# A change to a kernel

A Trainium2 kernel in raw Bass. Each change is traced through the code before it is run; then its result is given, and at the end why.

## The inputs

The reference program's inputs, by name, type and shape:

~~~text
x: float32 [32, 256, 256]
ctx_1024: float32 [32, 256, 256]
g_xattn: float32 [1]
g_ffn: float32 [1]
L0_xattn_Wq: float32 [256, 1024]
L0_xattn_Wkv: float32 [256, 2048]
L0_xattn_Wout: float32 [1024, 256]
L0_xattn_bout: float32 [256]
L0_ffn_ln1_g: float32 [256]
L0_ffn_ln1_b: float32 [256]
L0_ffn_w1: float32 [1024, 256]
L0_ffn_b1: float32 [1024]
L0_ffn_ln2_g: float32 [1024]
L0_ffn_ln2_b: float32 [1024]
L0_ffn_w2: float32 [256, 1024]
L0_ffn_b2: float32 [256]
~~~

## The kernel

This version passes the check below. Parts that the changes do not touch are left out, as marked.

~~~python
from contextlib import ExitStack
import concourse.bass as bass
from concourse import mybir
F32 = mybir.dt.float32
BF16 = mybir.dt.bfloat16
F16 = mybir.dt.float16
ALU = mybir.AluOpType
ACT = mybir.ActivationFunctionType
AX = mybir.AxisListType
P = 128
D = 256
H = 1024
KD = D // P
KH = H // P
T = 4
TOKENS = 32 * 256
S = TOKENS // (P * T)
LN_EPS = 1e-5
QEPS = 1e-5
QMAX = 127.0
ROUND = 1.5 * 2.0 ** 23
TINY = 2.0 ** -24
NPART = 3
NPROD = NPART * NPART
VEC = 4 * H // P
KINDS = 6
ROWS = 64
SETS = 6
def wait(engine, sem, value):
    if value > 0:
        engine.wait_ge(sem, value)
def live(k):
    return 0 <= k < S
def block_kernel(nc, x, ctx_in, g_x, g_f, Wkv, Wout, bout, ln1_g, ln1_b, w1, b1, ln2_g, ln2_b, w2, b2,
# ... lines 35 to 40 left out
    with stack:
        def sb(name, shape, dt=F32):
            return stack.enter_context(nc.sbuf_tensor(name, shape, dt))
        def sem(name):
            return stack.enter_context(nc.semaphore(name))
# ... lines 46 to 53 left out
        w2T = sb("w2T", [P, KH, D], F16)
# ... lines 55 to 58 left out
        deq = sb("deq", [P, 2])
        deq_inv = sb("deq_inv", [P, 2])
# ... lines 61 to 67 left out
        b2_rows = sb("b2_rows", [P, 2 * D], BF16)
        b1_rows = sb("b1_rows", [P, 2, H], BF16)
# ... lines 70 to 73 left out
        x1 = sb("x1", [P, SETS, T, D])
        res = sb("res", [P, 2, T, D])
        h1 = sb("h1", [P, T, D])
# ... lines 77 to 79 left out
        junk = sb("junk", [P, 2, H], BF16)
        y = sb("y", [P, 2, T, H])
        q2 = sb("q2", [P, T, H], F16)
        q2T = sb("q2T", [P, T, KH, P], F16)
        bn = sb("bn", [P, T, 6])
        gap1 = sb("gap1", [P, T])
        mean1 = sb("mean1", [P, T])
        usum = sb("usum", [P, T])
# ... lines 88 to 107 stand in the diff
        wv_raw, wout_raw = lend(u, 0, KD), lend(u, 1, KH)
        w1_raw, w2_raw = lend(y[:, 1, :, :], 0, KH), lend(y[:, 1, :, :], 1, KD)
        wvT = lend(y[:, 0, :, :], 0, KH)
        slot_a, slot_b, slot_c = [stack.enter_context(nc.psum_tensor(n, [P, 1024], F32))
                                  for n in ("slot_a", "slot_b", "slot_c")]
        bank_q = stack.enter_context(nc.psum_tensor("bank_q", [P, 512], F32))
        bank_f = stack.enter_context(nc.psum_tensor("bank_f", [P, 512], F32))
        parts_q = parts[:, :, 0:KINDS * NPROD].rearrange("p t (q j) -> p t q j", q=KINDS)
        stat_t = stat[:, :, :].rearrange("p q t -> p t q")
        wv_in, wout_in, w1_in, w2_in = sem("wv_in"), sem("wout_in"), sem("w1_in"), sem("w2_in")
        gates_in, vec_in = sem("gates_in"), sem("vec_in")
        g1_in, g2_in = sem("g1_in"), sem("g2_in")
        parts_out, rows_in, bout_in = sem("parts_out"), sem("rows_in"), sem("bout_in")
        consts, rows_zero, vec_zero = sem("consts"), sem("rows_zero"), sem("vec_zero")
        wv_turned, wv_copied = sem("wv_turned"), sem("wv_copied")
        wvo_done, wvo_copied = sem("wvo_done"), sem("wvo_copied")
        tanh_done = sem("tanh_done")
        prep = sem("prep")
        vec_split = sem("vec_split")
        wabs_done, wsum_done = sem("wabs_done"), sem("wsum_done")
        wscaled = sem("wscaled")
        wround_steps, wround_done = sem("wround_steps"), sem("wround_done")
        wT_done, wT_copied = sem("wT_done"), sem("wT_copied")
        x_loaded = [sem("x_loaded0"), sem("x_loaded1")]
        c_loaded = [sem("c_loaded0"), sem("c_loaded1")]
        stored = [sem("stored0"), sem("stored1")]
        q1T_in = sem("q1T_in")
        q2T_in = [sem(f"q2T_in{t}") for t in range(T)]
        ctxT_done, ctxT_copied = sem("ctxT_done"), sem("ctxT_copied")
        attn_done, x1_done = sem("attn_done"), sem("x1_done")
        bn_done, join_steps, var1_done = sem("bn_done"), sem("join_steps"), sem("var1_done")
        var2_done, rstd_done, std_done = sem("var2_done"), sem("rstd_done"), sem("std_done")
# ... lines 140 to 159 stand in the diff
        block = stack.enter_context(nc.Block())
        @block.sync
        def _(sp):
# ... lines 163 to 165 left out
            def load_x(k):
                wait(sp, x1_done, 2 * (k - 1))
                sp.dma_start(x_in[:, k % 2, :], x_v[k]).then_inc(x_loaded[k % 2], 16)
            def turn_first(k):
                wait(sp, q1_done, k + 1)
                wait(sp, hid_done, T * k)
                sp.dma_start_transpose(q1T[:, :, :], q1[:, :, :].rearrange("p t d -> p (t d)")) \
                    .then_inc(q1T_in, 16)
            def turn_second(k, t):
                wait(sp, q2_done, T * k + t + 1)
                wait(sp, ffn_done, T * (k - 1) + t + 1)
                sp.dma_start_transpose(q2T[:, t, :, :], q2[:, t, :]).then_inc(q2T_in[t], 16)
            def store(k, h):
                cols = slice(h * T * D // 2, (h + 1) * T * D // 2)
                wait(sp, final_done, T * k + 2 * h + 2)
# ... lines 181 to 228 left out
            sp.wait_ge(stored[0], 16 * S)
            sp.wait_ge(stored[1], 16 * S)
        @block.gpsimd
        def _(pool):
            nc.gpsimd.memset(vec[:, :], 0.0).then_inc(vec_zero, 1)
            nc.gpsimd.memset(ident_f[:, :], 0.0).then_inc(consts, 1)
            nc.gpsimd.memset(ones_f[:, :], 1.0).then_inc(consts, 1)
            pool.wait_ge(consts, 2)
            nc.gpsimd.affine_select(out=ident_f[:, :], in_=ident_f[:, :], compare_op=ALU.not_equal,
                                    fill=1.0, base=0, pattern=[[-1, P]], channel_multiplier=1) \
                .then_inc(consts, 1)
            pool.wait_ge(consts, 3)
            nc.gpsimd.tensor_copy(ident_b[:, :], ident_f[:, :]).then_inc(consts, 1)
            nc.gpsimd.memset(ones_b[:, :], 1.0).then_inc(consts, 1)
            nc.gpsimd.memset(bout_rows[:, :], 0.0).then_inc(rows_zero, 1)
            nc.gpsimd.memset(half_neg[:, :, :], -0.5).then_inc(consts, 1)
# ... lines 245 to 261 stand in the diff
                def gain_first(k):
                    wait(pool, x1_done, 2 * k + 2)
                    wait(pool, q1_done, k)
                    nc.gpsimd.tensor_tensor(
                        h1[:, :, :], x1[:, k % SETS, :, :],
                        g1_bc[:, :].unsqueeze(1).to_broadcast([P, T, D]), ALU.mult) \
                        .then_inc(gain1_done, 1)
                def gain(k, t):
                    wait(pool, q2_done, T * (k - 2) + t + 1)
# ... lines 271 to 278 stand in the diff
                        two = slice(2 * h, 2 * h + 2)
                        pool.wait_ge(x1_done, h + 1)
                        op = nc.gpsimd.tensor_tensor(
                            h1[:, two, :], x1[:, 0, two, :],
                            g1_bc[:, :].unsqueeze(1).to_broadcast([P, 2, D]), ALU.mult)
                    op.then_inc(gain1_done, 1)
# ... lines 285 to 300 stand in the diff
                body(i)
        @block.scalar
        def _(act):
            act.wait_ge(vec_zero, 1)
            at = 0
            for v in (b1, ln2_g, ln2_b, bout, ln1_g, ln1_b, b2):
                act.dma_start(vec[at:at + v.shape[0] // VEC, :],
                              v.rearrange("(p n) -> p n", n=VEC)).then_inc(vec_in, 16)
                at += v.shape[0] // VEC
            act.dma_start(tg[:, 0:1], g_x.rearrange("(a n) -> a n", a=1).to_broadcast([P, 1])) \
                .then_inc(gates_in, 16)
            act.dma_start(tg[:, 1:2], g_f.rearrange("(a n) -> a n", a=1).to_broadcast([P, 1])) \
                .then_inc(gates_in, 16)
            for n, slot in enumerate((slot_a, slot_b)):
                act.wait_ge(wv_turned, n + 1)
                nc.scalar.copy(wvT[:, 4 * n:4 * n + 4, :].rearrange("p k d -> p (k d)"), slot[:, :]) \
                    .then_inc(wv_copied, 1)
# ... lines 318 to 324 stand in the diff
                half = slice(512 * h, 512 * (h + 1))
                wait(act, ctxT_done, 2 * k + h + 1)
                wait(act, attn_done, 2 * (k - 1) + h + 1)
                nc.scalar.copy(ctxT[:, half], bank_q[:, :]).then_inc(ctxT_copied, 1)
            take_context(0, 0)
            take_context(0, 1)
            act.wait_ge(wvo_done, 1)
            nc.scalar.copy(wvo[:, :, :].rearrange("p k d -> p (k d)"), slot_c[:, 0:KD * D]) \
                .then_inc(wvo_copied, 1)
            def weight_copy(w, n):
                dst = w1T[:, n, :] if w == 0 else \
                    w2T[:, 4 * n:4 * n + 4, :].rearrange("p k d -> p (k d)")
                act.wait_ge(wT_done, 2 * w + n + 1)
                nc.scalar.activation(dst, (slot_a, slot_b)[n][:, :], ACT.Copy, bias=-ROUND) \
                    .then_inc(wT_copied, 1)
# ... lines 340 to 363 stand in the diff
                    wait(act, gain2_done, T * (i - 1) + t + 1)
# ... lines 365 to 371 stand in the diff
                    wait(act, square_done, T * i + t - 1)
                    nc.scalar.activation(junk[:, t % 2, :], u[:, t, :], ACT.Square, scale=-float(H),
                                         bias=usum[:, t:t + 1], accum_out=usq[:, t:t + 1]) \
                        .then_inc(square_done, 1)
# ... lines 376 to 392 left out
                if i == 0:
                    take_context(2, 0)
                    take_rows()
# ... lines 396 to 409 stand in the diff
                if live(i + 3) and i > 0:
                    take_context(i + 3, 0)
                if live(i):
                    gelu(1)
                    square(1)
                    gelu(2)
# ... lines 416 to 426 stand in the diff
        def _(dve):
            dve.wait_ge(vec_in, 16 * 7)
            nc.vector.tensor_copy(vec_parts[:, 0, :], vec[:, :]).then_inc(prep, 1)
            dve.wait_ge(prep, 1)
            nc.vector.tensor_tensor(vec_rest[:, :], vec[:, :], vec_parts[:, 0, :], ALU.subtract) \
# ... lines 432 to 435 left out
            nc.vector.tensor_tensor(vec_rest[:, :], vec_rest[:, :], vec_parts[:, 1, :],
                                    ALU.subtract).then_inc(prep, 1)
# ... lines 438 to 441 left out
            def sum_weights(w):
                dve.wait_ge((w1_in, w2_in)[w], 16)
                nc.vector.tensor_reduce(wsum[:, w:w + 1], raw(w), AX.X, ALU.add,
                                        apply_absolute_value=True).then_inc(wabs_done, 1)
            def scale_weights(w):
                one = slice(w, w + 1)
                base = 4 + 2 * w
# ... lines 449 to 451 left out
                dve.wait_ge(prep, base + 1)
                nc.vector.reciprocal(wscale[:, one], wmean[:, one]).then_inc(prep, 1)
                dve.wait_ge(prep, base + 2)
# ... lines 455 to 460 left out
                nc.vector.tensor_scalar(deq_inv[:, one], wscale[:, one], QMAX * TINY, None, ALU.mult) \
                    .then_inc(wscaled, 1)
            def round_weights(w, n):
                if n == 0:
                    dve.wait_ge(prep, 6 + 2 * w)
                    nc.vector.tensor_scalar(raw(w), raw(w), wscale[:, w:w + 1], ROUND, ALU.mult,
                                            ALU.add).then_inc(wround_steps, 1)
                else:
                    dve.wait_ge(wround_steps, w + 1)
# ... lines 470 to 502 stand in the diff
                        wait(dve, x_loaded[k % 2], 16 * (k // 2 + 1))
                    nc.vector.scalar_tensor_tensor(
                        out=x1[:, k % SETS, 2 * h:2 * h + 2, :].rearrange("p t d -> p (t d)"),
                        in0=attention_bank(k, h), scalar=tg[:, 0:1],
                        in1=x_in[:, k % 2, 512 * h:512 * (h + 1)], op0=ALU.mult, op1=ALU.add) \
                        .then_inc(x1_done, 1)
                def statistics(k, t):
                    if t % 2 == 0:
                        wait(dve, x1_done, 2 * k + t // 2 + 1)
                        wait(dve, join_steps, 3 * k)
# ... lines 513 to 515 left out
                def join(k, n):
                    if n == 0:
                        wait(dve, bn_done, k + 1)
                        wait(dve, std_done, i + 2)
                        wait(dve, split_steps, split_count(i))
                        nc.vector.tensor_tensor(mean1[:, :], bn[:, :, 1], bn[:, :, 4], ALU.add)
                        nc.vector.tensor_tensor(gap1[:, :], bn[:, :, 1], bn[:, :, 4], ALU.subtract)
                        nc.vector.tensor_tensor(var[:, 0, :], bn[:, :, 2], bn[:, :, 5], ALU.add) \
                            .then_inc(join_steps, 1)
                    elif n == 1:
                        wait(dve, join_steps, 3 * k + 1)
                        nc.vector.tensor_scalar(stat[:, 0, :], mean1[:, :], -0.5, None, ALU.mult)
                        nc.vector.tensor_tensor(gap1[:, :], gap1[:, :], gap1[:, :], ALU.mult) \
                            .then_inc(join_steps, 1)
                    elif n == 2:
                        wait(dve, join_steps, 3 * k + 2)
                        nc.vector.scalar_tensor_tensor(
                            out=var[:, 0, :], in0=gap1[:, :], scalar=D / 4.0, in1=var[:, 0, :],
                            op0=ALU.mult, op1=ALU.add).then_inc(join_steps, 1)
                    else:
                        wait(dve, join_steps, 3 * k + 3)
                        nc.vector.tensor_scalar(var[:, 0, :], var[:, 0, :], (1.0 + LN_EPS) / D,
                                                LN_EPS * LN_EPS, ALU.mult, ALU.add) \
                            .then_inc(var1_done, 1)
                def shift_first(k):
                    wait(dve, gain1_done, k + 1)
                    wait(dve, shift1_done, k + 1)
# ... lines 543 to 577 stand in the diff
                    wait(dve, gain2_done, T * k + t + 1)
# ... lines 579 to 620 stand in the diff
                    if t == 0:
# ... lines 622 to 628 stand in the diff
                    scale_weights(0)
                    round_weights(0, 0)
# ... lines 631 to 634 left out
                if i == -2:
# ... lines 636 to 642 left out
                        join(0, n)
                    scale_weights(1)
# ... lines 645 to 660 stand in the diff
                    for n in range(4):
# ... lines 662 to 673 stand in the diff
                    residual(2, 1)
                    statistics(2, 2)
# ... lines 676 to 748 stand in the diff
                    for k in range(KD):
                        turned = nc.tensor.transpose(
                            slot[:, m * D + k * P:m * D + (k + 1) * P],
                            wv_raw[:, k, (4 * n + m) * P:(4 * n + m + 1) * P], ident_f[:, :])
                turned.then_inc(wv_turned, 1)
# ... lines 754 to 760 stand in the diff
                    c = h * T * KD // 2 + b
                    turned = nc.tensor.transpose(bank_q[:, b * P:(b + 1) * P],
                                                 c_in[:, k % 2, c * P:(c + 1) * P],
                                                 ident_f[:, :])
                turned.then_inc(ctxT_done, 1)
            turn_context(0, 0)
# ... lines 767 to 778 left out
            def turn_weights(w, n):
# ... lines 780 to 782 left out
                slot = (slot_a, slot_b)[n]
# ... lines 784 to 789 left out
            turn_context(0, 1)
            sum_weights(0)
            combine(1).then_inc(wvo_done, 1)
            def body(i):
                def attention(k, h):
# ... lines 795 to 801 stand in the diff
                        acc = attention_bank(k, h)[:, (t % 2) * D:(t % 2 + 1) * D]
                        nc.tensor.matmul(acc, ones_b[:, :], bout_rows[:, :], start=True, stop=False)
                        for j in range(KD):
                            b = t * KD + j
                            product = nc.tensor.matmul(acc, ctxT[:, b * P:(b + 1) * P], wvo[:, j, :],
                                                       start=False, stop=(j == KD - 1))
                    product.then_inc(attn_done, 1)
                def turn_rows():
                    wait(pe, split_steps, split_count(i))
                    wait(pe, h1_done, min(i + 1, S))
                    wait(pe, y_done, T * (i - 1))
                    for a in range(2):
                        turned = nc.tensor.transpose(
                            slot_c[:, a * P // 2:(a + 1) * P // 2].bitcast(BF16),
                            parts[:, 2 * a:2 * a + 2, :].rearrange("p t r -> p (t r)"),
                            ident_b[:, :])
                    turned.then_inc(rows_done, 1)
                def correction(k, t):
# ... lines 820 to 826 stand in the diff
                def shift_first(k):
# ... lines 828 to 834 stand in the diff
                    slot = (slot_a, slot_b)[t % 2]
# ... lines 836 to 863 stand in the diff
                    attention(0, 0)
                    attention(0, 1)
                    sum_weights(1)
                    return
                if i == -2:
                    turn_context(1, 0)
# ... lines 870 to 873 left out
                if i == -1:
# ... lines 875 to 878 left out
                    pe.wait_ge(wscaled, 2)
# ... lines 880 to 885 left out
                if i == 0:
                    turn_rows()
                    pe.wait_ge(wT_copied, 4)
                    hidden(0)
                    shift_first(1)
                    hidden(1)
                    attention(2, 0)
                    attention(2, 1)
                    hidden(2)
                    turn_context(3, 0)
# ... lines 896 to 910 stand in the diff
                    correction(i - 1, 1)
                if live(i):
                    hidden(1)
                if live(i - 1):
# ... lines 915 to 934 stand in the diff
        'L0_ffn_ln1_g', 'L0_ffn_ln1_b', 'L0_ffn_w1', 'L0_ffn_b1', 'L0_ffn_ln2_g', 'L0_ffn_ln2_b',
        'L0_ffn_w2', 'L0_ffn_b2']
def kernel(**inputs):
# ... lines 938 to 948 left out
    shape = inputs['x'].shape
# ... lines 950 to 953 left out
~~~

## The check

Each version is built for the chip and then run in the instruction-level simulator with its race detector on. The run must end, and the outputs must be finite and agree with the reference within bounds. A version can fail by a data race, a semaphore race, a deadlock, NaN or inf, wrong values, a read of memory that it has not written, or a refusal by the build. The simulator fills memory that was never written with NaN and refuses most reads of bytes that still belong to an earlier tile.

## Change 1, to the kernel above

~~~diff
--- before.py
+++ after.py
@@ -88,20 +88,15 @@
         usq = sb("usq", [P, T])
         var = sb("var", [P, 2, T])
         rstd = sb("rstd", [P, 2, 2, T])
-        amax1 = sb("amax1", [P, T])
-        amax1_g = sb("amax1_g", [P, T])
-        amax1_inv = sb("amax1_inv", [P, T])
-        s1 = sb("s1", [P, T])
-        d1 = sb("d1", [P, 2, T])
-        amax2 = sb("amax2", [P, T])
-        amax2_g = sb("amax2_g", [P, T])
-        amax2_inv = sb("amax2_inv", [P, T])
-        s2 = sb("s2", [P, T])
-        d2 = sb("d2", [P, 2, T])
+        amax = sb("amax", [P, 2, T])
+        amax_g = sb("amax_g", [P, 2, T])
+        amax_inv = sb("amax_inv", [P, 2, T])
+        scale = sb("scale", [P, 2, T])
+        d12 = sb("d12", [P, 2, 2, T])
         stat = sb("stat", [P, KINDS, T])
         rest = sb("rest", [P, T, KINDS])
         parts = sb("parts", [P, T, ROWS], BF16)
-        rows = sb("rows", [P, 2, P], BF16)
+        rows = sb("rows", [P, 2, 2, P], BF16)
         def lend(buffer, half, blocks):
             return buffer[:, 2 * half:2 * half + 2, :].rearrange("p t n -> p (t n)") \
                 .rearrange("p (k n) -> p k n", k=blocks)
@@ -140,20 +135,22 @@
         split_steps = sem("split_steps")
         rows_done, rows_copied = sem("rows_done"), sem("rows_copied")
         gain1_done, shift1_done, h1_done = sem("gain1_done"), sem("shift1_done"), sem("h1_done")
-        first_steps, first_ready = sem("first_steps"), sem("first_ready")
+        amax1_done = sem("amax1_done")
+        scale_steps, scales_ready = sem("scale_steps"), sem("scales_ready")
         q1_done = sem("q1_done")
         hid_done, gelu_done, square_done = sem("hid_done"), sem("gelu_done"), sem("square_done")
         gain2_done, corr_done, y_done = sem("gain2_done"), sem("corr_done"), sem("y_done")
         amax2_done = sem("amax2_done")
-        second_steps, second_ready = sem("second_steps"), sem("second_ready")
         q2_done = sem("q2_done")
         ffn_done, final_done = sem("ffn_done"), sem("final_done")
         def attention_bank(k, h):
-            if h == 1 and k < 3:
+            if h == 0:
+                return bank_q[:, :]
+            if k < 3:
                 return slot_c[:, 512:1024] if k == 0 else bank_f[:, :]
-            return bank_q[:, :]
-        def second_count(k, pair):
-            return k + 1 if k < S - 1 else k + 1 + pair
+            return slot_b[:, 0:512]
+        def scales_after(i):
+            return i + 2 if i < S else S + 3
         bodies = range(-3, S + 2)
         def split_count(i):
             return 5 * (i + 2)
@@ -245,17 +242,18 @@
             nc.gpsimd.memset(parts[:, :, :], 0.0).then_inc(consts, 1)
             nc.gpsimd.memset(stat[:, :, :], 0.0).then_inc(consts, 1)
             nc.gpsimd.memset(var[:, :, :], 1.0).then_inc(consts, 1)
+            nc.gpsimd.memset(amax[:, :, :], 1.0).then_inc(consts, 1)
             nc.gpsimd.memset(ln1_rows[:, :].bitcast(F32), 0.0).then_inc(rows_zero, 1)
             nc.gpsimd.memset(b2_rows[:, :].bitcast(F32), 0.0).then_inc(rows_zero, 1)
             nc.gpsimd.memset(b1_rows[:, :, :].bitcast(F32), 0.0).then_inc(rows_zero, 1)
             nc.gpsimd.memset(ln2_rows[:, :, :].bitcast(F32), 0.0).then_inc(rows_zero, 1)
-            pool.wait_ge(consts, 9)
+            pool.wait_ge(consts, 10)
             def body(i):
                 def root(j):
                     wait(pool, var1_done, min(j + 2, S))
                     wait(pool, var2_done, j)
-                    wait(pool, first_ready, min(j, S))
-                    wait(pool, second_ready, j - 2)
+                    wait(pool, std_done, j + 1)
+                    wait(pool, scales_ready, scales_after(j - 2))
                     nc.gpsimd.tensor_tensor(rstd[:, j % 2, :, :], var[:, :, :], half_neg[:, :, :],
                                             ALU.pow) \
                         .then_inc(rstd_done, 1)
@@ -271,8 +269,42 @@
                     wait(pool, gelu_done, T * k + t + 1)
                     nc.gpsimd.tensor_tensor(y[:, k % 2, t, :], u[:, t, :], g2_bc[:, :],
                                             ALU.mult).then_inc(gain2_done, 1)
+                def variance(k):
+                    wait(pool, square_done, T * k + T)
+                    wait(pool, std_done, i + 2)
+                    wait(pool, split_steps, split_count(i))
+                    nc.gpsimd.tensor_scalar(stat[:, 2, :], usum[:, :], -1.0 / H, None, ALU.mult)
+                    nc.gpsimd.tensor_scalar(var[:, 1, :], usq[:, :], 1.0 / float(H) ** 3, LN_EPS,
+                                            ALU.mult, ALU.add).then_inc(var2_done, 1)
+                def deviations():
+                    wait(pool, rstd_done, i + 2)
+                    wait(pool, split_steps, split_count(i - 1))
+                    nc.gpsimd.tensor_tensor(stat[:, 1:4:2, :], var[:, :, :], rstd[:, i % 2, :, :],
+                                            ALU.mult).then_inc(std_done, 1)
+                def split(n):
+                    shape = [P, T, KINDS, NPART]
+                    if n == 0:
+                        wait(pool, std_done, min(i + 2, S + 2))
+                        wait(pool, join_steps, 3 * min(i + 2, S))
+                        wait(pool, scales_ready, scales_after(i - 1))
+                        wait(pool, rows_done, i + 1)
+                    else:
+                        wait(pool, split_steps, split_count(i - 1) + n)
+                    if n % 2 == 0:
+                        value = (stat_t, rest[:, :, :], rest[:, :, :])[n // 2]
+                        op = nc.gpsimd.tensor_copy(
+                            parts_q[:, :, :, 3 * (n // 2):3 * (n // 2) + 3],
+                            value.unsqueeze(3).to_broadcast(shape))
+                    else:
+                        value = (stat_t, rest[:, :, :])[n // 2]
+                        op = nc.gpsimd.tensor_tensor(rest[:, :, :], value,
+                                                     parts_q[:, :, :, 3 * (n // 2)], ALU.subtract)
+                    op.then_inc(split_steps, 1)
                 if -1 <= i <= S:
-                    wait(pool, split_steps, split_count(i))
+                    deviations()
+                if -1 <= i <= S + 1:
+                    for n in range(5):
+                        split(n)
                 if i == -2:
                     pool.wait_ge(g1_in, 16)
                     for h in range(2):
@@ -285,16 +317,14 @@
                 if i == 0:
                     pool.wait_ge(g2_in, 16)
                 if live(i - 1):
-                    if i > 1:
-                        gain(i - 1, 2)
                     gain(i - 1, 3)
                 if live(i + 1) and i > -1:
                     gain_first(i + 1)
                 if live(i):
                     gain(i, 0)
                     gain(i, 1)
-                if i == 0:
-                    gain(0, 2)
+                    gain(i, 2)
+                    variance(i)
                 if -1 <= i + 1 <= S:
                     root(i + 1)
             for i in bodies:
@@ -318,7 +348,7 @@
             act.wait_ge(vec_split, 1)
             act.dma_start(parts_dram[:, :].rearrange("j (p n) -> p j n", p=P), vec_parts[:, :, :]) \
                 .then_inc(parts_out, 16)
-            act.wait_ge(consts, 9)
+            act.wait_ge(consts, 10)
             act.wait_ge(gates_in, 32)
             nc.scalar.activation(tg[:, :], tg[:, :], ACT.Tanh).then_inc(tanh_done, 1)
             def take_context(k, h):
@@ -340,24 +370,24 @@
             def body(i):
                 def quantise_first(k, t):
                     if t == 0:
-                        wait(act, first_ready, k + 1)
+                        wait(act, scales_ready, scales_after(k - 1))
                         wait(act, q1T_in, 16 * k)
                     op = nc.scalar.activation(q1[:, t, :], h1[:, t, :], ACT.Copy,
-                                              scale=s1[:, t:t + 1])
+                                              scale=scale[:, 0, t:t + 1])
                     if t == T - 1:
                         op.then_inc(q1_done, 1)
                 def quantise(k, t):
-                    wait(act, second_ready, second_count(k, t // 2))
+                    wait(act, scales_ready, k + 3 + (t // 2 if k == S - 1 else 0))
                     wait(act, q2T_in[t], 16 * k)
                     nc.scalar.activation(q2[:, t, :], y[:, k % 2, t, :], ACT.Copy,
-                                         scale=s2[:, t:t + 1]).then_inc(q2_done, 1)
+                                         scale=scale[:, 1, t:t + 1]).then_inc(q2_done, 1)
                 def take_rows():
                     wait(act, rows_done, i + 2)
-                    wait(act, shift1_done, min(i + 1, S))
-                    wait(act, corr_done, T * (i - 1))
-                    wait(act, hid_done, T * min(i, S))
-                    wait(act, ffn_done, T * (i - 2))
-                    nc.scalar.copy(rows[:, :, :].rearrange("p a n -> p (a n)"),
+                    wait(act, shift1_done, min(i, S))
+                    wait(act, corr_done, T * (i - 2))
+                    wait(act, hid_done, T * (i - 1))
+                    wait(act, ffn_done, T * (i - 3))
+                    nc.scalar.copy(rows[:, i % 2, :, :].rearrange("p a n -> p (a n)"),
                                    slot_c[:, 0:P].bitcast(BF16)).then_inc(rows_copied, 1)
                 def gelu(t):
                     wait(act, hid_done, T * i + t + 1)
@@ -365,7 +395,7 @@
                     if t == 0:
                         wait(act, var2_done, i)
                     nc.scalar.activation(u[:, t, :], (slot_a, slot_b)[t % 2][:, :], ACT.Gelu,
-                                         scale=d1[:, i % 2, t:t + 1], accum_out=usum[:, t:t + 1]) \
+                                         scale=d12[:, (i - 1) % 2, 0, t:t + 1], accum_out=usum[:, t:t + 1]) \
                         .then_inc(gelu_done, 1)
                 def square(t):
                     wait(act, gelu_done, T * i + t + 1)
@@ -396,14 +426,16 @@
                     take_context(2, 1)
                 if live(i - 2):
                     quantise(i - 2, 0)
+                    if i == S + 1:
+                        quantise(i - 2, 1)
+                        quantise(i - 2, 2)
+                        quantise(i - 2, 3)
+                if i > 0:
+                    take_rows()
+                if live(i - 2) and i <= S:
                     quantise(i - 2, 1)
-                if 0 < i <= S:
-                    take_rows()
-                if live(i - 2):
                     quantise(i - 2, 2)
                     quantise(i - 2, 3)
-                if i == S + 1:
-                    take_rows()
                 if live(i):
                     gelu(0)
                     square(0)
@@ -416,11 +448,13 @@
                     square(2)
                 if i == 0:
                     take_context(3, 0)
+                if live(i + 3) and i > 0:
+                    take_context(i + 3, 1)
                 if live(i):
                     gelu(3)
                     square(3)
-                if live(i + 3) and i > -3:
-                    take_context(i + 3, 1)
+                if i == 0:
+                    take_context(3, 1)
             for i in bodies:
                 body(i)
         @block.vector
@@ -470,33 +504,6 @@
                     nc.vector.tensor_scalar(raw(w), raw(w), ROUND + 1.0, ROUND - 1.0, ALU.min,
                                             ALU.max).then_inc(wround_done, 1)
             def body(i):
-                def deviations():
-                    wait(dve, rstd_done, i + 2)
-                    wait(dve, split_steps, split_count(i - 1))
-                    nc.vector.tensor_tensor(stat[:, 1:4:2, :], var[:, :, :], rstd[:, i % 2, :, :],
-                                            ALU.mult) \
-                        .then_inc(std_done, 1)
-                def split(n):
-                    shape = [P, T, KINDS, NPART]
-                    if n == 0:
-                        wait(dve, std_done, min(i + 2, S + 2))
-                        wait(dve, join_steps, 3 * min(i + 2, S))
-                        wait(dve, first_ready, min(i + 1, S))
-                        wait(dve, second_ready, second_count(i - 2, 1))
-                        wait(dve, var2_done, min(i, S))
-                        wait(dve, rows_done, i + 1)
-                    else:
-                        wait(dve, split_steps, split_count(i - 1) + n)
-                    if n % 2 == 0:
-                        value = (stat_t, rest[:, :, :], rest[:, :, :])[n // 2]
-                        op = nc.vector.tensor_copy(
-                            parts_q[:, :, :, 3 * (n // 2):3 * (n // 2) + 3],
-                            value.unsqueeze(3).to_broadcast(shape))
-                    else:
-                        value = (stat_t, rest[:, :, :])[n // 2]
-                        op = nc.vector.tensor_tensor(rest[:, :, :], value,
-                                                     parts_q[:, :, :, 3 * (n // 2)], ALU.subtract)
-                    op.then_inc(split_steps, 1)
                 def residual(k, h):
                     wait(dve, attn_done, 2 * k + h + 1)
                     if h == 0:
@@ -543,35 +550,10 @@
                     nc.vector.tensor_tensor(h1[:, :, :].rearrange("p t d -> p (t d)"),
                                             h1[:, :, :].rearrange("p t d -> p (t d)"),
                                             slot_c[:, :], ALU.add).then_inc(h1_done, 1)
-                def first(k, n):
-                    if n == 0:
-                        wait(dve, h1_done, k + 1)
-                        nc.vector.tensor_reduce(amax1[:, :], h1[:, :, :], AX.X, ALU.max,
-                                                apply_absolute_value=True).then_inc(first_steps, 1)
-                    elif n == 1:
-                        wait(dve, first_steps, 4 * k + 1)
-                        nc.vector.tensor_tensor(amax1_g[:, :], amax1[:, :], rstd[:, i % 2, 0, :],
-                                                ALU.mult).then_inc(first_steps, 1)
-                    elif n == 2:
-                        wait(dve, first_steps, 4 * k + 2)
-                        nc.vector.tensor_scalar(amax1_g[:, :], amax1_g[:, :], QEPS, None, ALU.max) \
-                            .then_inc(first_steps, 1)
-                    elif n == 3:
-                        wait(dve, first_steps, 4 * k + 3)
-                        nc.vector.reciprocal(amax1_inv[:, :], amax1_g[:, :]).then_inc(first_steps, 1)
-                    else:
-                        wait(dve, first_steps, 4 * k + 4)
-                        wait(dve, gelu_done, T * (k - 1))
-                        wait(dve, q1_done, k)
-                        if k == 0:
-                            dve.wait_ge(wscaled, 1)
-                        nc.vector.tensor_scalar(stat[:, 4, :], amax1_inv[:, :], deq_inv[:, 0:1], None,
-                                                ALU.mult)
-                        nc.vector.tensor_scalar(d1[:, k % 2, :], amax1_g[:, :], deq[:, 0:1], None,
-                                                ALU.mult)
-                        nc.vector.scalar_tensor_tensor(
-                            out=s1[:, :], in0=amax1_inv[:, :], scalar=QMAX * TINY,
-                            in1=rstd[:, i % 2, 0, :], op0=ALU.mult, op1=ALU.mult).then_inc(first_ready, 1)
+                def first_max(k):
+                    wait(dve, h1_done, k + 1)
+                    nc.vector.tensor_reduce(amax[:, 0, :], h1[:, :, :], AX.X, ALU.max,
+                                            apply_absolute_value=True).then_inc(amax1_done, 1)
                 def row(k, t):
                     line = y[:, k % 2, t, :]
                     wait(dve, corr_done, T * k + t + 1)
@@ -579,42 +561,38 @@
                     nc.vector.tensor_tensor(line, line, slot_c[:, :], ALU.add).then_inc(y_done, 1)
                 def row_max(k, t):
                     wait(dve, y_done, T * k + t + 1)
-                    nc.vector.tensor_reduce(amax2[:, t:t + 1], y[:, k % 2, t, :], AX.X, ALU.max,
+                    nc.vector.tensor_reduce(amax[:, 1, t:t + 1], y[:, k % 2, t, :], AX.X, ALU.max,
                                             apply_absolute_value=True).then_inc(amax2_done, 1)
-                def second(k, n, those=slice(0, T)):
-                    base = 4 * (k + those.start // 2)
-                    if n == 0:
-                        wait(dve, amax2_done, T * k + those.stop)
-                        nc.vector.tensor_tensor(amax2_g[:, those], amax2[:, those],
-                                                rstd[:, i % 2, 1, those], ALU.mult).then_inc(second_steps, 1)
-                    elif n == 1:
-                        wait(dve, second_steps, base + 1)
-                        nc.vector.tensor_scalar(amax2_g[:, those], amax2_g[:, those], QEPS, None,
-                                                ALU.max).then_inc(second_steps, 1)
-                    elif n == 2:
-                        wait(dve, second_steps, base + 2)
-                        if k == 0:
-                            dve.wait_ge(wscaled, 2)
-                        nc.vector.reciprocal(amax2_inv[:, those], amax2_g[:, those]) \
-                            .then_inc(second_steps, 1)
-                        nc.vector.tensor_scalar(d2[:, k % 2, those], amax2_g[:, those], deq[:, 1:2],
-                                                None, ALU.mult).then_inc(second_steps, 1)
-                    else:
-                        wait(dve, second_steps, base + 4)
-                        wait(dve, q2_done, T * (k - 1) + those.stop)
-                        nc.vector.tensor_scalar(stat[:, 5, those], amax2_inv[:, those],
-                                                deq_inv[:, 1:2], None, ALU.mult)
-                        nc.vector.scalar_tensor_tensor(
-                            out=s2[:, those], in0=amax2_inv[:, those], scalar=QMAX * TINY,
-                            in1=rstd[:, i % 2, 1, those], op0=ALU.mult, op1=ALU.mult) \
-                            .then_inc(second_ready, 1)
-                def variance(k):
-                    wait(dve, square_done, T * k + T)
-                    wait(dve, std_done, i + 2)
+                def scales(kinds=slice(0, 2), those=slice(0, T)):
+                    shape = [P, kinds.stop - kinds.start, those.stop - those.start]
+                    base = 3 * (i + 1 + (those.start > 0))
+                    one = (slice(None), kinds, those)
+                    power = rstd[:, i % 2, kinds, those]
+                    if kinds.start == 0:
+                        wait(dve, amax1_done, i + 2)
+                    wait(dve, amax2_done, T * (i - 1) + those.stop)
+                    wait(dve, rstd_done, i + 2)
                     wait(dve, split_steps, split_count(i))
-                    nc.vector.tensor_scalar(stat[:, 2, :], usum[:, :], -1.0 / H, None, ALU.mult)
-                    nc.vector.tensor_scalar(var[:, 1, :], usq[:, :], 1.0 / float(H) ** 3, LN_EPS,
-                                            ALU.mult, ALU.add).then_inc(var2_done, 1)
+                    nc.vector.tensor_tensor(amax_g[one], amax[one], power, ALU.mult) \
+                        .then_inc(scale_steps, 1)
+                    wait(dve, scale_steps, base + 1)
+                    nc.vector.tensor_scalar(amax_g[one], amax_g[one], QEPS, None, ALU.max) \
+                        .then_inc(scale_steps, 1)
+                    wait(dve, scale_steps, base + 2)
+                    nc.vector.reciprocal(amax_inv[one], amax_g[one]).then_inc(scale_steps, 1)
+                    wait(dve, gelu_done, T * i)
+                    nc.vector.tensor_tensor(d12[:, i % 2, kinds, those], amax_g[one],
+                                            deq[:, kinds].unsqueeze(2).to_broadcast(shape), ALU.mult)
+                    wait(dve, scale_steps, base + 3)
+                    wait(dve, q1_done, min(i + 1, S))
+                    wait(dve, q2_done, T * (i - 2) + those.stop)
+                    nc.vector.tensor_tensor(stat[:, kinds.start + 4:kinds.stop + 4, those],
+                                            amax_inv[one],
+                                            deq_inv[:, kinds].unsqueeze(2).to_broadcast(shape),
+                                            ALU.mult)
+                    nc.vector.scalar_tensor_tensor(
+                        out=scale[one], in0=amax_inv[one], scalar=QMAX * TINY, in1=power,
+                        op0=ALU.mult, op1=ALU.mult).then_inc(scales_ready, 1)
                 def final(k, t):
                     if t % 2 == 0:
                         wait(dve, ffn_done, T * k + t + 2)
@@ -622,7 +600,7 @@
                         wait(dve, stored[k % 2], 32 * (k // 2))
                     nc.vector.scalar_tensor_tensor(
                         out=res[:, k % 2, t, :], in0=bank_f[:, D * (t % 2):D * (t % 2 + 1)],
-                        scalar=d2[:, k % 2, t:t + 1], in1=x1[:, k % SETS, t, :], op0=ALU.mult,
+                        scalar=d12[:, (k + 1) % 2, 1, t:t + 1], in1=x1[:, k % SETS, t, :], op0=ALU.mult,
                         op1=ALU.add).then_inc(final_done, 1)
                 if i == -3:
                     sum_weights(0)
@@ -645,16 +623,14 @@
                     round_weights(1, 0)
                     return
                 if i == -1:
-                    deviations()
-                    for n in range(5):
-                        split(n)
                     residual(1, 0)
                     statistics(1, 0)
                     statistics(1, 1)
                     round_weights(1, 1)
                     shift_first(0)
-                    for n in range(5):
-                        first(0, n)
+                    first_max(0)
+                    dve.wait_ge(wscaled, 2)
+                    scales()
                     residual(1, 1)
                     statistics(1, 2)
                     statistics(1, 3)
@@ -662,12 +638,9 @@
                         join(1, n)
                     return
                 if i == 0:
-                    deviations()
-                    for n in range(5):
-                        split(n)
                     shift_first(1)
-                    for n in range(5):
-                        first(1, n)
+                    first_max(1)
+                    scales()
                     residual(2, 0)
                     statistics(2, 0)
                     statistics(2, 1)
@@ -676,73 +649,55 @@
                     statistics(2, 3)
                     for n in range(4):
                         join(2, n)
-                    variance(0)
-                    return
-                splitting = i <= S + 1
-                if i <= S:
-                    deviations()
-                if splitting:
-                    split(0)
+                    return
                 if live(i + 2):
                     residual(i + 2, 0)
-                if splitting:
-                    split(1)
-                if live(i + 2):
                     statistics(i + 2, 0)
-                if splitting:
-                    split(2)
-                if live(i + 2):
                     statistics(i + 2, 1)
-                if splitting:
-                    split(3)
-                if live(i - 3):
-                    final(i - 3, 2)
-                if splitting:
-                    split(4)
-                if live(i - 3):
-                    final(i - 3, 3)
-                if live(i + 2):
                     residual(i + 2, 1)
                     statistics(i + 2, 2)
                     statistics(i + 2, 3)
+                if i == S + 2:
+                    final(i - 3, 2)
+                    final(i - 3, 3)
                 if live(i - 1):
                     row(i - 1, 0)
                     row_max(i - 1, 0)
+                    if live(i - 3):
+                        final(i - 3, 2)
+                        final(i - 3, 3)
                     row(i - 1, 1)
                     row_max(i - 1, 1)
                     if i == S:
-                        for n in range(4):
-                            second(i - 1, n, slice(0, 2))
+                        scales(slice(1, 2), slice(0, 2))
                     row(i - 1, 2)
                     row_max(i - 1, 2)
-                if live(i - 1):
                     row(i - 1, 3)
                     row_max(i - 1, 3)
+                if i == S + 1:
+                    final(i - 3, 2)
+                    final(i - 3, 3)
                 if live(i - 2):
                     final(i - 2, 0)
                     final(i - 2, 1)
                 if live(i + 1):
                     shift_first(i + 1)
-                for n in range(4):
-                    if live(i + 2):
+                if live(i + 2):
+                    for n in range(4):
                         join(i + 2, n)
-                if live(i):
-                    variance(i)
                 if live(i + 1):
-                    first(i + 1, 0)
-                for n in range(4):
-                    if i == S:
-                        second(i - 1, n, slice(2, 4))
-                    elif live(i - 1):
-                        second(i - 1, n)
-                    if live(i + 1):
-                        first(i + 1, n + 1)
+                    first_max(i + 1)
+                    scales()
+                if i == S - 1:
+                    scales(slice(1, 2))
+                if i == S:
+                    scales(slice(1, 2), slice(2, 4))
             for i in bodies:
                 body(i)
             body(S + 2)
         @block.tensor
         def _(pe):
-            pe.wait_ge(consts, 9)
+            pe.wait_ge(consts, 10)
             pe.wait_ge(wv_in, 16)
             for n, slot in enumerate((slot_a, slot_b)):
                 for m in range(4):
@@ -754,7 +709,7 @@
             def turn_context(k, h):
                 if h == 0:
                     wait(pe, c_loaded[k % 2], 16 * (k // 2 + 1))
-                    wait(pe, x1_done, 2 * k)
+                    wait(pe, x1_done, 2 * k - 1)
                 else:
                     wait(pe, ctxT_copied, 2 * k + 1)
                 for b in range(T * KD // 2):
@@ -795,7 +750,7 @@
                     if h == 0:
                         wait(pe, ctxT_copied, 2 * k + 2)
                     elif k > 2:
-                        wait(pe, x1_done, 2 * k + 1)
+                        wait(pe, gelu_done, T * (k - 2))
                     else:
                         wait(pe, x1_done, 2 * k)
                     for t in (2 * h, 2 * h + 1):
@@ -820,7 +775,7 @@
                     wait(pe, rows_copied, k + 3)
                     wait(pe, y_done, T * k + t)
                     for n in range(2):
-                        terms = nc.tensor.matmul(slot_c[:, 512 * n:512 * (n + 1)], rows[:, t // 2, :],
+                        terms = nc.tensor.matmul(slot_c[:, 512 * n:512 * (n + 1)], rows[:, (k + 1) % 2, t // 2, :],
                                                  ln2_rows[:, t % 2, 512 * n:512 * (n + 1)],
                                                  start=True, stop=True)
                     terms.then_inc(corr_done, 1)
@@ -828,7 +783,7 @@
                     wait(pe, rows_copied, k + 1)
                     wait(pe, y_done, T * (k - 1))
                     for a in range(2):
-                        terms = nc.tensor.matmul(slot_c[:, 512 * a:512 * (a + 1)], rows[:, a, :],
+                        terms = nc.tensor.matmul(slot_c[:, 512 * a:512 * (a + 1)], rows[:, (k - 1) % 2, a, :],
                                                  ln1_rows[:, :], start=True, stop=True)
                     terms.then_inc(shift1_done, 1)
                 def hidden(t):
@@ -836,28 +791,29 @@
                     if t == 0:
                         wait(pe, q1T_in, 16 * (i + 1))
                         wait(pe, rows_copied, i + 2)
+                    if t == 1 and i > 0:
+                        wait(pe, x1_done, 2 * min(i + 3, S))
                     wait(pe, gelu_done, T * i + t - 1)
                     for n in range(2):
                         half = slice(512 * n, 512 * (n + 1))
-                        nc.tensor.matmul(slot[:, half], rows[:, t // 2, :], b1_rows[:, t % 2, half],
-                                         start=True, stop=False)
+                        nc.tensor.matmul(slot[:, half], rows[:, i % 2, t // 2, :],
+                                         b1_rows[:, t % 2, half], start=True, stop=False)
                         for k in range(KD):
                             product = nc.tensor.matmul(slot[:, half], q1T[:, t * KD + k, :],
                                                        w1T[:, k, half], start=False,
                                                        stop=(k == KD - 1))
                     product.then_inc(hid_done, 1)
-                def second_product(k, pair):
-                    wait(pe, final_done, T * k + 2 * pair)
-                    for t in (2 * pair, 2 * pair + 1):
-                        acc = bank_f[:, (t % 2) * D:(t % 2 + 1) * D]
-                        wait(pe, q2T_in[t], 16 * (k + 1))
-                        for j in range(KH):
-                            nc.tensor.matmul(acc, q2T[:, t, j, :], w2T[:, j, :], start=(j == 0),
-                                             stop=False)
-                        wait(pe, rows_copied, k + 4)
-                        nc.tensor.matmul(acc, rows[:, pair, :],
-                                         b2_rows[:, (t % 2) * D:(t % 2 + 1) * D], start=False,
-                                         stop=True).then_inc(ffn_done, 1)
+                def second_product(k, t):
+                    acc = bank_f[:, D * (t % 2):D * (t % 2 + 1)]
+                    wait(pe, final_done, T * k + 2 * (t // 2))
+                    wait(pe, q2T_in[t], 16 * (k + 1))
+                    for j in range(KH):
+                        nc.tensor.matmul(acc, q2T[:, t, j, :], w2T[:, j, :], start=(j == 0),
+                                         stop=False)
+                    wait(pe, rows_copied, k + 4)
+                    nc.tensor.matmul(acc, rows[:, k % 2, t // 2, :],
+                                     b2_rows[:, D * (t % 2):D * (t % 2 + 1)], start=False,
+                                     stop=True).then_inc(ffn_done, 1)
                 if i == -3:
                     pe.wait_ge(wvo_copied, 1)
                     pe.wait_ge(bout_in, 16)
@@ -896,15 +852,18 @@
                     hidden(3)
                     turn_context(3, 1)
                     attention(3, 0)
-                    return
-                if live(i + 2):
-                    attention(i + 2, 1)
+                    attention(3, 1)
+                    return
+                if live(i + 3):
+                    turn_context(i + 3, 0)
                 if i <= S + 1:
                     turn_rows()
+                if live(i - 3):
+                    second_product(i - 3, 2)
                 if live(i - 1):
                     correction(i - 1, 0)
-                if live(i + 3) and i > -3:
-                    turn_context(i + 3, 0)
+                if live(i - 3):
+                    second_product(i - 3, 3)
                 if live(i):
                     hidden(0)
                 if live(i - 1):
@@ -915,20 +874,23 @@
                     correction(i - 1, 2)
                 if live(i):
                     hidden(2)
+                if live(i + 3):
+                    turn_context(i + 3, 1)
                 if live(i - 1):
                     correction(i - 1, 3)
+                if live(i):
+                    hidden(3)
                 if live(i - 2):
                     second_product(i - 2, 0)
-                if live(i):
-                    hidden(3)
+                    second_product(i - 2, 1)
+                if i == S + 1:
+                    second_product(i - 2, 2)
+                    second_product(i - 2, 3)
                 if live(i + 1):
                     shift_first(i + 1)
-                if live(i + 3) and i > -3:
-                    turn_context(i + 3, 1)
-                if live(i - 2):
-                    second_product(i - 2, 1)
                 if live(i + 3):
                     attention(i + 3, 0)
+                    attention(i + 3, 1)
             for i in bodies:
                 body(i)
 _INS = ['x', 'ctx_1024', 'g_xattn', 'g_ffn', 'L0_xattn_Wkv', 'L0_xattn_Wout', 'L0_xattn_bout',
~~~

### Trace

1. Hunks in order (S = 8192/512 = 16).
- SBUF: `amax1/amax2`, `s1/s2`, `d1/d2` merge into `amax`, `scale`, `d12`; `rows` gains a 2-deep set.
- Semaphores: `first_*`/`second_*` become `amax1_done`, `scale_steps`, `scales_ready`. `attention_bank` sends h=1, k>=3 to `slot_b[:, 0:512]`.
- Pool: a memset of `amax`, `consts` 10, new waits in `root`; `variance`, `deviations`, `split` arrive from Vector; gains move.
- Scalar: new scale waits, looser `take_rows` waits, `d12` in `gelu`, new order.
- Vector: `first`/`second` become `first_max`/`scales`; finals move.
- Tensor: `turn_context` waits 2k-1, `attention` h=1 waits on `gelu_done`, `hidden(1)` waits on `x1_done`, `second_product` is per tile, new order.

2. Do the constants agree? `consts` increments: ident, ones, select, copy, ones_b, half_neg, parts, stat, var, amax = 10. All three changed waits say 10. `amax[:, 1, :]` is read at i=-1 and 0 before any `row_max`; the memset gives 1.0, and `scales` waits `rstd_done`, raised by Pool after its own wait for 10.

3. Does `scales_ready` count right? Body -1 gives 1, body 0 gives 2, body 14 gives 16. Body 15 fails `live(16)` and runs `scales(slice(1, 2))`: 17. Body 16 runs two halves: 18, 19. `scales_after(i)` = i+2 gives 17 at 15, and S+3 = 19 at 16. `quantise_first(k)` waits k+1, which is body k-1. `quantise(13)` waits 16 (body 14), `quantise(14)` waits 17, `quantise(15)` waits 18 or 19. All meet the call that writes their scale.

4. `scale_steps`: base = 3*(i+1), so 0 at -1. Seventeen calls precede body 16, giving 51 = 3*17; the second half uses 54. The three increments and waits per call match. `d12` precedes the last wait and is not incremented, but `scales_ready` on a later instruction of the same in-order engine follows it.

5. Are the parities right? `d12[i%2]` holds kind 0 for tile i+1 and kind 1 for tile i-1. `gelu` in body i+1 reads `(i'-1)%2` = i%2. `final(k)` reads `(k+1)%2` with i = k+1. Overwrites: kind 0 was used by tile i-1's gelu, closed by `wait(dve, gelu_done, T * i)`. Kind 1 belonged to tile i-3, whose finals 2 and 3 now sit earlier in the same Vector body and are covered by the `ffn_done` wait of `final(i-2, 0)`, since `second_product(i-2, 0)` waited `final_done` T*(i-2). At i=16 the early half-call writes columns 0:2, and tile 13's finals 2, 3 precede it.

6. Can `scale[1]` be overwritten under a reader? The wait is `T * (i - 2) + those.stop`; with stop 4 it is T*(i-1), all of tile i-2. With stop 2 at i=16 it covers tiles 0, 1 of 14, the columns written. `scale[0]` waits `q1_done` i+1. Closed.

7. Pool chain. `root(-1)` in body -2 raises `rstd_done` to 1, and `deviations` at -1 waits 1 and raises `std_done` to 1. `split(0)` waits `std_done` 1, `join_steps` 3, the rest zero. Steps then run 5(i+1)+n. The Trainium skill warns that consecutive Pool instructions are no barrier between cores; here every reader waits on its producer's semaphore or on one raised behind it, and each core reads its own partitions.

8. Does dropping `var2_done` from `split` expose `stat[:, 2, :]`? `variance(i)` writes it, then `var2_done`; `root(i+1)` waits `var2_done` i+1, `deviations` of body i+1 waits that root, and `split` waits `std_done`. Ordered. The old readers of `stat` are closed by `split_steps` in `variance`, `scales` and `deviations`.

9. `rstd[j%2]` overwrite: readers are `deviations(j-2)` and `scales` of body j-2, covered by `std_done` j+1 and `scales_after(j-2)`. For j=16 that is 16, body 14. Good.

10. `rows[i%2]`: `take_rows` in body i replaces body i-2's set. That set fed `shift_first(i-1)` (count i), corrections of tile i-3 (T*(i-2)), hidden of i-2 (T*(i-1)), `second_product(i-4)` (T*(i-3)). The four waits are exactly these. Reader parities: correction `(k+1)%2` with i=k+1, shift `(k-1)%2`, hidden i%2, second product k%2 with i=k+2; its tiles 2, 3 run in body k+3, still before body k+4's copy.

11. `slot_b` as an attention bank. `attention(i+3, 1)` ends body i and waits `gelu_done` T*(i+1), so both slots are drained. `hidden(1)` of the next body waits `x1_done` 2*min(i+3, S), the residual of that data. Body 1 waits 8, after `residual(3, 1)`. `hidden(0)` uses `slot_a`. No bank meeting.

12. `bank_q`: `turn_context(k, 0)` waits 2k-1, which is `residual(k-1, 0)`, the only remaining reader there. Closed, since h=1 has left that bank. `bank_f`: even finals wait `ffn_done` for the pair, and both products of the next pair wait `final_done` for the previous pair. Each column group ends before the next `start` clears the bank's bits.

13. Deadlock, middle trip i=5. Tensor: `turn_context(8, 0)` needs `residual(7, 0)`, first in Vector body 5, fed by body 4's attention. `turn_rows` needs Pool's split, which needs body 4's `scales`. `second_product(2, 2)` needs `final(2, 1)` from Vector body 4. Correction 0 feeds `row(4, 0)`; `second_product(2, 3)` follows, then Vector's `final(2, 2)`. `hidden(1)` needs `residual(7, 1)`, before the rows. `turn_context(8, 1)` needs Scalar's half 0 after `square(0)`. `gelu(3)` follows `take_context(8, 1)`, whose transpose precedes `hidden(3)`. `gelu(3)` also needs `gain(4, 3)`, early in Pool body 5. `second_product(3, 0)` needs `final(2, 3)`. No cycle.

14. Tail. At 17 Tensor runs `second_product(14, 2..3)`, then all of tile 15; `final(15, 0..1)` in Vector 17 release tiles 2, 3, and body 18 runs `final(15, 2..3)`. Scalar's `quantise(15, *)` precedes `take_rows` and needs 19, reached in Vector 16. Pool's split at 17 waits 19. `rows_done` counts reach 19 for `rows_copied` k+4 = 19.

15. Is anything unseen able to close a cycle? The sync order and the context loads are left out. `final(i-3, 2..3)` now follows `turn_context(i+3, 0)`, so a sync queue that stored tile i-3 before loading context i+3 would jam. This cannot be checked from the printed lines.

16. Legality: Pool operands are all SBUF; `deq[:, kinds].unsqueeze(2)` broadcasts to [P, 2, 4] or narrower, and pointer scales stay [P, 1]. `dve.wait_ge(wscaled, 2)` precedes the first read of `deq`. Growth is about 512 bytes for `rows`; the total cannot be formed.

17. Weighing: no fault in printed lines. The riskiest new access is attention in `slot_b`, closed by `wait(pe, x1_done, 2 * min(i + 3, S))` and the `gelu_done` wait. Residual risk is a hang through the unseen sync order. Forecast: a pass.

Verdict before the run: it passes the check (chance of passing: 80 in 100).

### Result

The version passed the check.

## Why change 1 passed

A near version deadlocked:

~~~text
DeadlockException: Deadlock detected!
simulate(): machine quiescent with 5 timeline(s) still parked — deadlock:
  Core 0: PL waits for DVE, DVE waits for PE, PE waits for PL.
  Core 0: PL is stuck at I-1129 (EventSemaphore, just before kernel.py:295): scales_ready (Sem157) is 16 and must be >= 17. DVE I-3257 (TensorScalarPtr, kernel.py:593) would add 1, but comes 15 instructions after I-3231, where DVE is stuck; 1 more instruction would add to it.
[cut]
~~~

From that version to this one:

~~~diff
--- before.py
+++ after.py
@@ -384,5 +384,5 @@
                 def take_rows():
                     wait(act, rows_done, i + 2)
-                    wait(act, shift1_done, i)
+                    wait(act, shift1_done, min(i, S))
                     wait(act, corr_done, T * (i - 2))
                     wait(act, hid_done, T * (i - 1))
@@ -689,4 +689,6 @@
                     first_max(i + 1)
                     scales()
+                if i == S - 1:
+                    scales(slice(1, 2))
                 if i == S:
                     scales(slice(1, 2), slice(2, 4))
@@ -882,4 +884,7 @@
                     second_product(i - 2, 0)
                     second_product(i - 2, 1)
+                if i == S + 1:
+                    second_product(i - 2, 2)
+                    second_product(i - 2, 3)
                 if live(i + 1):
                     shift_first(i + 1)
~~~

`scales_ready` could most easily break where the regular calls stop. Bodies -1 to 14 each run `scales()`, raising it to 16. In body 15 `live(i + 1)` fails. Yet `scales_after(15)` is 17, and Pool's `split(0)` in body 16 waits for it through `wait(pool, scales_ready, scales_after(i - 1))`.

The near version lacked `scales(slice(1, 2))` under `if i == S - 1`. Its message fits: Pool is stuck because `scales_ready` is 16 and must be 17. The only printed Pool wait for 17 is that one; `root` asks at most 16. The next increment is Vector's half call in body 16, after `row(15, 0)` and `row(15, 1)`. The message puts it 15 instructions past the point where Vector is stuck, and its other adder is the second half.

Likely the cycle is: `row(15, 0)` needs `correction(15, 0)`, which Tensor issues after `turn_rows`, and that waits for 90 `split_steps` from the stuck Pool. For Vector and Tensor the printed part of the message names no semaphore.

The added call raises the count to 17 in Vector body 15, before those rows, and the halves give 18 and 19. The deciding rule, a wait ending only on increments that do not depend on it, comes from code and message.

The trace in hindsight. Step 3 decided it: "Body 15 fails `live(16)` and runs `scales(slice(1, 2))`: 17" is the count the near version lacked. Recounted: `consts` 10; base 51 and 54 in body 16; `rows_done` 19; `rows` growth 512 bytes.

Step 3 paired that count with `quantise(14)` but did not name Pool's body-16 `split`, the wait that hung; step 14 checked only the split of body 17. Step 13 walked one middle trip, where this fault cannot show.

Step 15 rested on the left-out sync lines and said so; the pass settles that doubt for the simulator, with no hang there. The pass also fits the bank and parity claims of steps 5, 11 and 12, without settling the chip.

To carry over. When per-kind calls are merged into one that raises a shared counter, recount the counter through the first trip where the merged call is skipped, and check that the increment meeting each engine's wait is not queued behind work that needs that engine.
